# A change to a kernel

A Trainium2 kernel in raw Bass. Each change is traced through the code before it is run; then its result is given, and at the end why.

## The inputs

From the reference program:

~~~python
kernel_name = 'mk_decoder_postln_d2_seqx_r4_80c7e3'
~~~

The reference program's inputs, by name, type and shape:

~~~text
x: float32 [8, 256, 256]
ctx_1024: float32 [8, 120, 256]
L0_attn_kernel: float32 [3, 16, 256, 64]
L0_attn_WO: float32 [1, 1024, 256]
L0_xattn_Wq: float32 [256, 256]
L0_xattn_bq: float32 [256]
L0_xattn_Wk: float32 [256, 256]
L0_xattn_bk: float32 [256]
L0_xattn_Wv: float32 [256, 256]
L0_xattn_bv: float32 [256]
L0_xattn_Wo: float32 [256, 256]
L0_xattn_bo: float32 [256]
L0_ffn_w_gate: float32 [1024, 256]
L0_ffn_w_up: float32 [1024, 256]
L0_ffn_w_down: float32 [256, 1024]
L1_attn_ln1_g: float32 [256]
L1_attn_ln1_b: float32 [256]
L1_attn_ln2_g: float32 [256]
L1_attn_ln2_b: float32 [256]
L1_attn_Wq: float32 [256, 256]
L1_attn_bq: float32 [256]
L1_attn_Wk: float32 [256, 256]
L1_attn_bk: float32 [256]
L1_attn_Wv: float32 [256, 256]
L1_attn_bv: float32 [256]
L1_attn_Wi: float32 [256, 1]
L1_attn_bi: float32 [1]
L1_attn_Wf: float32 [256, 1]
L1_attn_bf: float32 [1]
L1_attn_Wo: float32 [256, 256]
L1_attn_bo: float32 [256]
L1_attn_W1: float32 [256, 768]
L1_attn_b1: float32 [768]
L1_attn_W2: float32 [768, 256]
L1_attn_b2: float32 [256]
L1_xattn_Wq: float32 [256, 256]
L1_xattn_bq: float32 [256]
L1_xattn_Wk1: float32 [256, 256]
L1_xattn_bk1: float32 [256]
L1_xattn_Wk2: float32 [256, 256]
L1_xattn_bk2: float32 [256]
L1_xattn_Wv1: float32 [256, 256]
L1_xattn_bv1: float32 [256]
L1_xattn_Wv2: float32 [256, 256]
L1_xattn_bv2: float32 [256]
L1_xattn_Wo: float32 [256, 256]
L1_xattn_bo: float32 [256]
L1_xattn_g0: float32 [256]
L1_xattn_beta0: float32 [256]
L1_xattn_g1: float32 [256]
L1_xattn_beta1: float32 [256]
L1_ffn_cn_w1: float32 [256, 256]
L1_ffn_cn_b1: float32 [256]
L1_ffn_cn_w2: float32 [256, 128]
L1_ffn_cn_b2: float32 [128]
L1_ffn_cn_w3: float32 [128, 64]
L1_ffn_cn_b3: float32 [64]
L1_ffn_cn_w4: float32 [64, 1]
L1_ffn_cn_b4: float32 [1]
L1_ffn_gc_w1: float32 [256, 128]
L1_ffn_gc_b1: float32 [128]
L1_ffn_gc_w2: float32 [128, 64]
L1_ffn_gc_b2: float32 [64]
L1_ffn_gc_w3: float32 [64, 1]
L1_ffn_gc_b3: float32 [1]
L1_ffn_adaptive_range: float32 [1]
~~~

## The kernel

This version passes the check below. Parts that the changes do not touch are left out, as marked.

~~~python
from contextlib import ExitStack
import concourse.bass as bass
from concourse import mybir
ALU = mybir.AluOpType
ACT = mybir.ActivationFunctionType
AX = mybir.AxisListType
F32 = mybir.dt.float32
BF16 = mybir.dt.bfloat16
P = 128
EPS = 1e-5
MAGIC = 12582912.0
COL_NAMES = ["L0_xattn_bq", "L0_xattn_bk", "L1_attn_ln1_g", "L1_attn_ln1_b", "L1_attn_ln2_g",
# ... lines 13 to 19 left out
    def __init__(self, sem, per, before=0, stride=1):
        self.sem, self.per, self.before, self.stride = sem, per, before, stride
    def rises(self, k):
        return self.before + self.stride * (k - 1) + 1
def first_pass(it):
    return isinstance(it, int) and it == 0
def wait(engine, signal, it, k):
    if signal.rises(k) > 0:
        engine.wait_ge(signal.sem, it * signal.per + signal.rises(k))
# ... lines 29 to 31 left out
def decoder(nc, I, out):
    x, ctx_in = I["x"], I["ctx_1024"]
    B, S, D = x.shape
# ... lines 35 to 37 left out
    KD = D // P
    NB = 2
    NI = B // NB
    T = NB * S // P
    TS = S // P
    N = NB * S
    J = H * DH0 // P
# ... lines 45 to 49 left out
    G3 = I["L1_ffn_cn_w3"].shape[1]
    CYCLES = 3
    NC = NB * M
    W0 = 1.0 / (DH0 * DH0 * H)
    with ExitStack() as es:
        def sb(name, shape, dt=F32):
            return es.enter_context(nc.sbuf_tensor(name, shape, dt))
        def signal(name, per=1):
            return Signal(es.enter_context(nc.semaphore(name)), per)
# ... lines 59 to 65 left out
        def bank(n):
            return PS[:, n, :]
# ... lines 68 to 79 left out
        def view(room, first, parts, shape, dt=F32):
            n = 1
            for d in shape:
                n *= d
            words = n if dt == F32 else n // 2
            flat = room[0:parts, first:first + words]
            flat = flat if dt == F32 else flat.bitcast(dt)
            names = ["abcde"[i] for i in range(len(shape))]
            return flat.rearrange("p (%s) -> p %s" % (" ".join(names), " ".join(names)),
                                  **dict(zip(names[1:], shape[1:])))
        wq0 = sb("wq0", [P, KD, H * DH0])
        wk0 = sb("wk0", [P, KD, H * DH0])
        wv0 = sb("wv0", [P, KD, H * DH0])
        wo0 = sb("wo0", [P, J, D])
# ... lines 94 to 103 left out
        n_w1 = view(late, 7168, P, [KD, D])
        n_w2 = view(late, 7680, P, [KD, G2])
        g_w1 = view(late, 7936, P, [KD, G2])
# ... lines 107 to 112 left out
        col, first = {}, 0
# ... lines 114 to 130 left out
        w_sum = sb("w_sum", [P, 3])
# ... lines 132 to 144 stand in the diff
        k0 = sb("k0", [P, 2, NB, 2, S])
# ... lines 146 to 150 left out
        o0t = view(work, 8192, P, [J, N])
# ... lines 152 to 210 left out
        e1 = view(work, 0, M, [2, HP, 2, S])
# ... lines 212 to 219 stand in the diff
        cpl = sb("cpl", [P, T])
        ncpl = sb("ncpl", [P, T])
# ... lines 222 to 233 stand in the diff
                                               "cols", "rows")}
# ... lines 235 to 238 left out
        small_ready = signal("small_ready")
# ... lines 240 to 245 left out
        w_rounded = signal("w_rounded")
        prep16_turned = signal("prep16_turned")
        prep16_kept = signal("prep16_kept")
        signs_done = signal("signs_done")
        TURNS = ("xa", "x1", "h", "m", "x4", "z0", "c0", "c1", "c2")
        turned, kept = signals("turned", TURNS, NB), signals("turn_kept", TURNS, NB)
        NORMS = ("1", "2", "3", "h", "m", "4", "z0", "z1", "5", "out")
        summed = signals("summed", [n for n in NORMS if n not in ("h", "m", "z0")], NB)
        stats, aggr, var_ready = (signals(n, NORMS, NB) for n in ("stats", "aggr", "var_ready"))
        rstd_ready, shift_ready = signals("rstd_ready", NORMS, NB), signals("shift_ready", NORMS, NB)
# ... lines 256 to 259 left out
        q0_done, k0_done = signal("q0_done", J), signal("k0_done", J)
        q0_kept, k0_kept = signal("q0_kept", J), signal("k0_kept", J)
        U0 = J * NB
# ... lines 263 to 266 left out
        av0_done, o0_kept = signal("av0_done", U0), signal("o0_kept", J)
        y0_done = signal("y0_done", TS)
# ... lines 269 to 303 left out
        GX = NB * KD
        q1_done, q1_kept = signal("q1_done", NB), signal("q1_kept", NB)
        s1_done, m1_done, p1_done = (signal(n, GX * HC) for n in ("s1_done", "m1_done", "p1_done"))
        i1_done, v1p_done, av1_done = (signal(n, 2 * GX) for n in ("i1_done", "v1p_done", "av1_done"))
# ... lines 308 to 311 left out
        x4b_done, z1g_done = signal("x4b_done"), signal("z1g_done", TS)
# ... lines 313 to 348 left out
                sp.dma_start(wo0[e * DH0:(e + 1) * DH0, :, :], wo[e]).then_inc(got["o0"].sem, 16)
# ... lines 350 to 378 left out
        def _(pe):
# ... lines 380 to 399 left out
            def project_rows(it, lhs, weight, kc, width, t, n):
                for k in range(kc):
                    mm = pe.matmul(bank(n)[:, (t % 2) * width:(t % 2 + 1) * width], lhs[:, k, t * P:(t + 1) * P],
                                   weight[:, k, :], start=(k == 0), stop=(k == kc - 1))
                return mm
# ... lines 405 to 434 left out
            def values0(it):
                if first_pass(it):
                    pe.wait_ge(got["v0"].sem, 16 * KD)
                for n in range(2 * T):
                    t, h = n // 2, n % 2
                    if n % (2 * TS) == 0:
                        wait(pe, kept["xa"], it, t // TS + 1)
# ... lines 442 to 459 stand in the diff
                wait(pe, k0_kept, it, j + 1)
# ... lines 461 to 476 left out
            def weigh0(it, u):
# ... lines 478 to 480 left out
                if b == 0:
                    wait(pe, o0_kept, it, j)
                for tt in range(TS):
                    for hh in range(2):
                        mm = pe.matmul(bank(6)[hh * DH0:(hh + 1) * DH0, b * S:(b + 1) * S],
# ... lines 486 to 499 stand in the diff
                    pe.wait_ge(prep_kept.sem, 4)
# ... lines 501 to 505 left out
            def context_feature_major(n, weight, src, done):
# ... lines 507 to 510 left out
                mm.then_inc(done.sem, 1)
            def context_token_major(n, weight, src, done):
# ... lines 513 to 516 left out
                mm.then_inc(done.sem, 1)
# ... lines 518 to 586 left out
            def down(it, t):
# ... lines 588 to 628 left out
            def mlp1(it, u):
                b, c0 = u // (C1 // 2), 2 * (u % (C1 // 2))
# ... lines 631 to 657 left out
            def weigh_1(it, m):
# ... lines 659 to 666 left out
                mm.then_inc(av1_done.sem, 1)
# ... lines 668 to 674 left out
            def out_1(it, b):
# ... lines 676 to 682 stand in the diff
                    else:
                        wait(pe, st_done, it, NB * (r - 1) + b + 1)
                    turn(it, "c%d" % r, xs["5"] if r == 0 else state[:, (r - 1) % 2], b)
                for b in range(NB):
                    wait(pe, kept["c%d" % r], it, b + 1)
# ... lines 688 to 693 stand in the diff
                        mm = pe.matmul(bank(4 + b)[:, 0:S], n_w2[:, k, :], h1[:, k, b * S:(b + 1) * S],
                                       start=(k == 0), stop=(k == KD - 1))
                    mm.then_inc(hh2_done.sem, 1)
                if r == 0:
                    global_net_2(it)
                for b in range(NB):
                    wait(pe, hh2_kept, it, NB * r + b + 1)
                    pe.matmul(bank(4 + b)[0:G3, S:2 * S], n_w3[:, :], h2[:, b * S:(b + 1) * S], start=True, stop=True
                              ).then_inc(hh3_done.sem, 1)
                if r == 0:
                    global_net_3(it)
                for b in range(NB):
                    wait(pe, hh3_kept, it, NB * r + b + 1)
                    for ts in range(TS):
                        t = TS * b + ts
                        mm = pe.matmul(bank(4 + b)[:, ts:ts + 1], h3[:, t * P:(t + 1) * P], n_w4[:, :], start=True, stop=True)
                    mm.then_inc(tf_done.sem, 1)
# ... lines 711 to 715 left out
            def global_net_2(it):
                wait(pe, gg1_kept, it, 1)
                pe.matmul(bank(6)[0:G3, NB:2 * NB], g_w2[:, :], gh1[:, :], start=True, stop=True).then_inc(gg2_done.sem, 1)
# ... lines 719 to 723 left out
            def start0(it):
                wait(pe, x_in, it, 16)
                for b in range(NB):
# ... lines 727 to 740 stand in the diff
                        if first_pass(it):
# ... lines 742 to 749 left out
                    if u == 8:
# ... lines 751 to 757 stand in the diff
                for n in range(UX + 1):
# ... lines 759 to 779 left out
            def layer1(it):
# ... lines 781 to 801 left out
                wait(pe, o1_kept, it, GX - 1)
                turn_normed(it, "z0", xs["z0"], 0)
                weigh_1(it, 2 * GX - 1)
                out_1(it, 0)
# ... lines 806 to 813 stand in the diff
                queries_1(it, b)
            def context_rest(it):
                for kv in range(2):
                    context1(it, kv)
                for kv in range(2):
                    context1_values(it, kv)
# ... lines 820 to 825 stand in the diff
            pe.wait_ge(got["x1"].sem, 16 * 2)
            pe.wait_ge(got["ffn1"].sem, 16 * 7)
            pe.wait_ge(small_ready.sem, N_SMALL)
            with pe.Fori(1, NI) as it:
# ... lines 830 to 844 stand in the diff
                                            scale=scale[:, c:c + 1], bias=bias[:, c:c + 1])
                op.then_inc(kept[name].sem, 1)
            def keep_queries(it, b, n, dst, bias, done, signal_kept):
                wait(act, done, it, b + 1)
# ... lines 849 to 852 left out
            def apply_norm(it, name, src, dst, b):
                wait(act, shift_ready[name], it, b + 1)
                for t in range(TS * b, TS * b + TS):
                    op = act.activation(dst[:, t, :], src(t), ACT.Identity, scale=rstd[:, t:t + 1], bias=nshift[:, t:t + 1])
                op.then_inc(normed[name].sem, 1)
            def of_res(t):
                return res[:, t, :]
            def keep_cross_weights():
                for i, n in enumerate(xw_names):
                    act.wait_ge(prep_turned.sem, i + 1)
                    act.copy(x0w[n][:, :, :].rearrange("p k d -> p (k d)"), bank(7)).then_inc(prep_kept.sem, 1)
            def keep_ffn_weights():
                for i, (n, w) in enumerate((("gate", wg16), ("up", wu16), ("down", wd16))):
                    for g in range(2):
                        u = 2 * i + g
                        act.wait_ge(prep16_turned.sem, u + 1)
                        dst = w[:, g, :] if n != "down" else w[:, 4 * g:4 * g + 4, :].rearrange("p k d -> p (k d)")
                        act.copy(dst, bank16(7)).then_inc(prep16_kept.sem, 1)
            def keep_q0(it, j):
                wait(act, q0_done, it, j + 1)
                act.mul(q0[:, j % 2, :], bank(0), W0).then_inc(q0_kept.sem, 1)
# ... lines 874 to 881 left out
            def keep_e0t(it, u):
                wait(act, t0_done, it, 2 * u + 2)
                act.copy(e0t[:, u % 2, 1, :, :].rearrange("p a b -> p (a b)"), bank(5)).then_inc(t0_kept_a.sem, 1)
            def keep_o0(it, j):
                wait(act, av0_done, it, NB * (j + 1))
                act.copy(o0t[:, j, :], bank(6)).then_inc(o0_kept.sem, 1)
# ... lines 888 to 902 stand in the diff
                    if u >= 2 and u % 2 == 1:
                        keep_o0(it, (u - 2) // 2)
                    if u % 2 == 0 and u // 2 + 1 < J:
# ... lines 906 to 911 stand in the diff
                        wait(act, ctx_turned, it, 1)
                        act.copy(ctxt[:, :, :].rearrange("p k n -> p (k n)"), bank(7)[:, 0:KD * NC]).then_inc(ctx_kept.sem, 1)
                    if u == 14 and first_pass(it):
# ... lines 915 to 922 stand in the diff
                        m = (n - 1) // 2
# ... lines 924 to 936 left out
                def keep_hidden(t):
                    wait(act, hq_turned, it, t + 1)
                    act.copy(hqt[:, t % 2, :, :].rearrange("p c s -> p (c s)"), bank16(4 + t % 2)).then_inc(hq_kept.sem, 1)
                keep_quantized(0)
                for t in range(T):
# ... lines 942 to 951 left out
                    wait(act, hq_turned, it, t - 1)
# ... lines 953 to 958 stand in the diff
            def context_rest(it):
                for kv in range(2):
                    wait(act, k1_done, it, kv + 1)
                    for c in range(KD):
                        op = act.activation(k1[:, kv, c, :], bank(kv)[:, c * NC:(c + 1) * NC], ACT.Identity,
                                            bias=col["L1_xattn_bk%d" % (kv + 1)][:, c:c + 1])
                    op.then_inc(k1_kept.sem, 1)
            def layer1(it):
# ... lines 967 to 976 left out
                for b in range(NB):
# ... lines 978 to 981 left out
                                            bias=bias_t[:, TS * b + tt:TS * b + tt + 1])
# ... lines 983 to 995 stand in the diff
                        wait(act, lm_done, it, u - 1)
# ... lines 997 to 1002 left out
# ... lines 1003 to 1012 stand in the diff
                    if r == 0:
                        wait(act, av1_done, it, m - 1)
# ... lines 1015 to 1019 left out
                    if n == GX // 2 * HC + 9:
                        apply_norm(it, "z0", lambda t: bank(2 + t // 2)[:, (t % 2) * D:(t % 2 + 1) * D], xs["z0"], 0)
# ... lines 1022 to 1030 stand in the diff
                    for b in range(NB):
                        wait(act, hh1_done, it, NB * r + b + 1)
                        for c in range(KD):
                            op = act.activation(h1[:, c, b * S:(b + 1) * S], bank(2 + b)[:, c * S:(c + 1) * S], ACT.Gelu,
                                                bias=col["L1_ffn_cn_b1"][:, c:c + 1])
                        op.then_inc(hh1_kept.sem, 1)
                    if r == 0:
# ... lines 1038 to 1043 stand in the diff
                                       bias=col["L1_ffn_cn_b2"][:, 0:1]).then_inc(hh2_kept.sem, 1)
                    if r == 0:
                        wait(act, gg2_done, it, 1)
                        act.activation(gh2[:, :], bank(6)[0:G3, NB:2 * NB], ACT.Gelu, bias=g_b2[:, 0:1]).then_inc(gg2_kept.sem, 1)
# ... lines 1048 to 1059 left out
            act.dma_start(cols[:, :], I["cols"]).then_inc(got["cols"].sem, 16)
            act.dma_start(n_b3[:, :], I["L1_ffn_cn_b3"].rearrange("(p c) -> p c", c=1)).then_inc(got["cols"].sem, 16)
            act.dma_start(g_b2[:, :], I["L1_ffn_gc_b2"].rearrange("(p c) -> p c", c=1)).then_inc(got["cols"].sem, 16)
            act.dma_start(rows[:, :, :], I["rows"].partition_broadcast(P)).then_inc(got["rows"].sem, 16)
# ... lines 1064 to 1078 stand in the diff
        def _(dve):
            def norm_stats(it, name, src, b):
# ... lines 1081 to 1091 left out
                dve.tensor_scalar(nmean[:, h], mv[:, h, 0], -1.0, None, ALU.mult).then_inc(var_ready[name].sem, 1)
            def norm_summed(it, name, b):
                wait(dve, summed[name], it, b + 1)
                norm_stats(it, name, of(res), b)
            def of(tile):
                return lambda t: tile[:, t, :]
            def halfbank(first, hf):
                return bank(first + hf).rearrange("p (t d) -> p t d", t=2)
            def pair(tile, hf):
                return tile[:, 2 * hf:2 * hf + 2, :]
# ... lines 1102 to 1113 left out
            def round_weight(i, n, step):
                flat = wn[n][:, :, :].rearrange("p a b -> p (a b)")
                if step == 0:
                    dve.wait_ge(w_scaled.sem, 2)
                    dve.tensor_scalar(flat, flat, w_scale[:, i:i + 1], MAGIC, ALU.mult, ALU.add).then_inc(w_rounding.sem, 1)
# ... lines 1119 to 1121 left out
                else:
                    dve.wait_ge(w_rounding.sem, 2 * i + 2)
                    dve.tensor_scalar(wn16[n][:, :], flat, -1.0, None, ALU.max).then_inc(w_rounded.sem, 1)
            def keep_k0(it, j):
                wait(dve, k0_done, it, j + 1)
                for hh in range(2):
                    rows = slice(hh * DH0, (hh + 1) * DH0)
                    op = dve.tensor_copy(k0[rows, j % 2, :, hh, :], bank(1)[rows, :].rearrange("p (b s) -> p b s", b=NB))
                op.then_inc(k0_kept.sem, 1)
# ... lines 1131 to 1139 left out
            def keep_e0t(it, u):
# ... lines 1141 to 1161 stand in the diff
                    if first_pass(it):
                        if 2 <= u < 5:
                            sum_weight(u - 2, ("gate", "up", "down")[u - 2])
# ... lines 1165 to 1180 left out
                    if u == 8:
                        wait(dve, vx_done, it, 1)
                        for b in range(NB):
                            op = dve.tensor_tensor(vxp[:, b, :, ::2, :],
                                                   bank(7)[0:M, b * D:(b + 1) * D].rearrange("p (a e d) -> p a e d", e=2, d=DH),
                                                   row["L0_xattn_bv"][0:M, :].rearrange("p (a e d) -> p a e d", e=2, d=DH), ALU.add)
# ... lines 1187 to 1193 stand in the diff
                    wait(dve, xb_done, it, 1)
                    dve.tensor_tensor(pair(res, b), halfbank(4, b), pair(xb, b), ALU.add).then_inc(summed["2"].sem, 1)
                    norm_summed(it, "2", b)
# ... lines 1197 to 1238 left out
                for t in range(T):
# ... lines 1240 to 1256 left out
                    dve.tensor_scalar(hscale[:, one], hinv[:, one], 127.0, None, ALU.mult).then_inc(h_scale.sem, 1)
# ... lines 1258 to 1263 stand in the diff
                    for t in range(TS * b, TS * b + TS):
                        op = dve.scalar_tensor_tensor(out=res[:, t, :], in0=bank(6 + b)[:, (t % 2) * D:(t % 2 + 1) * D],
                                                      scalar=down_scale[:, t:t + 1], in1=xs["2"][:, t, :],
                                                      op0=ALU.mult, op1=ALU.add)
                    op.then_inc(summed["3"].sem, 1)
# ... lines 1269 to 1273 left out
            def context_rest(it):
                for kv in range(2):
                    wait(dve, v1_done, it, kv + 1)
                    for b in range(NB):
                        op = dve.tensor_tensor(v1[:, kv, b, :], bank(2 + kv)[0:M, b * D:(b + 1) * D],
                                               row["L1_xattn_bv%d" % (kv + 1)][0:M, :], ALU.add)
                    op.then_inc(v1_kept.sem, 1)
            def layer1(it):
                wait(dve, fi_done, it, NB)
                dve.tensor_tensor(z_fi[:, :, :], bank(6)[:, 0:2 * T].rearrange("p (t e) -> p t e", e=2),
                                  bfi[:, :].unsqueeze(1).to_broadcast([P, T, 2]), ALU.add).then_inc(fi_z.sem, 1)
                wait(dve, fi_z, it, 1)
                dve.scalar_tensor_tensor(out=za_fi[:, :, :], in0=z_fi[:, :, :], scalar=-1.0, in1=z_fi[:, :, :],
                                         op0=ALU.mult, op1=ALU.max).then_inc(fi_abs.sem, 1)
# ... lines 1288 to 1340 left out
                def scale_values(m):
# ... lines 1342 to 1346 left out
                    wait(dve, av1_done, it, m - 1)
# ... lines 1348 to 1352 left out
                def keep_o1(g):
                    b, c = g // KD, g % KD
                    wait(dve, av1_done, it, 2 * g + 2)
# ... lines 1356 to 1360 left out
                for n in range(GX * HC):
                    m, par, r = n // HP, n // HP % 2, n % HP
                    wait(dve, s1_done, it, n + 1)
                    if r == 0:
# ... lines 1365 to 1371 stand in the diff
                    if n == GX // 2 * HC + 7:
                        stats_z0(0)
# ... lines 1374 to 1380 stand in the diff
                    wait(dve, out0_done, it, b + 1)
# ... lines 1382 to 1394 stand in the diff
                                      ).then_inc(x5_signed.sem, 1)
                for r in range(CYCLES):
                    if r == 0:
                        wait(dve, kept["c0"], it, NB)
# ... lines 1399 to 1405 left out
                        dve.tensor_scalar(base[:, :], gth[:, :], reach7[:, 0:1], 0.1, ALU.mult, ALU.add)
# ... lines 1407 to 1412 stand in the diff
                        h = slice(TS * b, TS * b + TS)
                        wait(dve, tf_tanh, it, NB * r + b + 1)
                        dve.tensor_scalar(cpl[:, h], tf[:, h], reach3[:, 0:1], base[:, b:b + 1], ALU.mult, ALU.add)
# ... lines 1416 to 1424 left out
                for b in range(NB):
# ... lines 1426 to 1429 left out
                    dve.scalar_tensor_tensor(out=pair(res, b)[:, :, 64:128], in0=start[:, :, 64:128], scalar=-1.0,
                                             in1=final[:, :, 64:128], op0=ALU.mult, op1=ALU.subtract
                                             ).then_inc(summed["out"].sem, 1)
# ... lines 1433 to 1437 left out
            dve.wait_ge(got["cols"].sem, 16 * N_COLS)
            dve.wait_ge(got["rows"].sem, 16 * N_ROWS)
            for dst, src, f in ((half_b4, b4, 0.5), (half_gb3, gb3, 0.5), (reach3, reach, 0.3), (reach7, reach, 0.7),
# ... lines 1441 to 1457 stand in the diff
        def _(pool):
            def pause(k):
                pool.tensor_tensor(pool_pause[:, k % 2:k % 2 + 1], minus_half[:, 0:1], minus_half[:, 0:1], ALU.add)
            def rstd_of(it, name, b):
                h = slice(TS * b, TS * b + TS)
                wait(pool, var_ready[name], it, b + 1)
                pool.tensor_tensor(rstd[:, h], var[:, h], minus_half[:, h], ALU.pow).then_inc(rstd_ready[name].sem, 1)
                wait(pool, rstd_ready[name], it, b + 1)
                pool.tensor_tensor(nshift[:, h], nmean[:, h], rstd[:, h], ALU.mult).then_inc(shift_ready[name].sem, 1)
# ... lines 1467 to 1473 stand in the diff
                    for st in range(TS):
                        for hh in range(2):
# ... lines 1476 to 1481 stand in the diff
                    pause(m)
                    for h in range(HC):
                        op = pool.tensor_scalar(kxm[:, m % 2, h, :], kx[:, c, b * M:(b + 1) * M],
                                                head_mask[:, h:h + 1], 1.0, ALU.mult, ALU.mult)
                    op.then_inc(kxm_done.sem, 1)
                wait(pool, av0_done, it, U0)
                wait(pool, kx_kept, it, 1)
                mask_x(0)
                mask_x(1)
                rstds_of(it, "1")
                wait(pool, normed["1"], it, NB)
                wait(pool, y0_done, it, TS)
                pool.tensor_tensor(xb[:, :, :], xs["1"][:, :, :], row["L0_xattn_bo"][:, :].unsqueeze(1).to_broadcast([P, T, D]),
                                   ALU.add).then_inc(xb_done.sem, 1)
                mask_x(2)
                mask_x(3)
                for n in ("2", "3", "h"):
                    rstds_of(it, n)
            def layer1(it):
# ... lines 1501 to 1516 left out
                pool.tensor_tensor(xb1[:, :, :], xs["4"][:, :, :], row["L1_xattn_beta1"][:, :].unsqueeze(1).to_broadcast([P, T, D]),
                                   ALU.add).then_inc(x4b_done.sem, 1)
                mask_1(2)
                mask_1(3)
                for b in range(NB):
                    rstd_of(it, "z0", b)
                    wait(pool, normed["z0"], it, b + 1)
                    h = slice(TS * b, TS * b + TS)
                    pool.tensor_tensor(aff[:, h, :], xs["z0"][:, h, :],
                                       row["L1_xattn_g0"][:, :].unsqueeze(1).to_broadcast([P, TS, D]), ALU.mult
                                       ).then_inc(z0g_done.sem, 1)
                    wait(pool, z0g_done, it, b + 1)
# ... lines 1529 to 1535 stand in the diff
            pool.memset(upto[:, :], 1.0).then_inc(filled.sem, 1)
# ... lines 1537 to 1560 left out
            pool.wait_ge(const_ready.sem, N_CONST)
# ... lines 1562 to 1569 stand in the diff
        "L1_attn_ln1_g", "L1_attn_ln1_b", "L1_attn_ln2_g", "L1_attn_ln2_b", "L1_attn_Wv", "L1_attn_bv",
# ... lines 1571 to 1598 left out
~~~

## The check

Each version is built for the chip and then run in the instruction-level simulator with its race detector on. The run must end, and the outputs must be finite and agree with the reference within bounds. A version can fail by a data race, a semaphore race, a deadlock, NaN or inf, wrong values, a read of memory that it has not written, or a refusal by the build. The simulator fills memory that was never written with NaN and refuses most reads of bytes that still belong to an earlier tile.

## Change 1, to the kernel above

~~~diff
--- before.py
+++ after.py
@@ -132,13 +132,15 @@
         xa = sb("xa", [P, T, D])
         ctx = sb("ctx", [M, NB, D])
         x3_room, xh_room, x5_room = sb("x3_room", [P, T * D]), sb("xh_room", [P, T * D]), sb("x5_room", [P, T * D])
-        xs = {n: sb("x_" + n, [P, T, D]) for n in ("1", "2")}
+        x1_room = sb("x1_room", [P, T * D])
+        xs = {"1": view(x1_room, 0, P, [T, D]), "2": sb("x_2", [P, T, D])}
         xs["m"] = xs["z0"] = xs["z1"] = xs["1"]
         xs["4"] = xs["2"]
         xs["3"], xs["h"], xs["5"] = (view(r, 0, P, [T, D]) for r in (x3_room, xh_room, x5_room))
         y = xs["5"]
         res = sb("res", [P, T, D])
         turned_a = sb("turned_a", [P, KD, N])
+        turned_x = view(x3_room, 0, P, [KD, N])
         work = sb("work", [P, 14016])
         v0 = view(work, 0, P, [T, H * DH0])
         q0 = view(work, 12288, P, [2, N])
@@ -212,8 +214,8 @@
         v1p = sb("v1p", [M, 2, HP, 2, 2, DH])
         o1 = view(work, 9984, P, [KD, N])
         aff = gated
-        state = view(work, 0, P, [2, T, D])
-        h1 = view(work, 2048, P, [KD, N])
+        state = view(work, 4096, P, [2, T, D])
+        h1 = view(work, 6144, P, [KD, N])
         h2 = view(work, 9984, P, [N])
         h3 = view(work, 9984 + N, G3, [N])
         tf = sb("tf", [P, T])
@@ -222,12 +224,12 @@
         gsum = sb("gsum", [P, KD, NB])
         gh1 = sb("gh1", [P, NB])
         gh2 = sb("gh2", [G3, NB])
-        gh2w = view(work, 3072, G3, [NB, P])
+        gh2w = view(work, 7168, G3, [NB, P])
         gth = sb("gth", [P, NB])
         base, nbase = sb("base", [P, NB]), sb("nbase", [P, NB])
         x0n = {n: view(late, 6144 + 512 * i, P, [KD, D]) for i, n in enumerate(xw_names)}
         wn = {"gate": view(late, 0, P, [C0, D]), "up": view(late, 2048, P, [C0, D]), "down": view(late, 4096, P, [KD, F0])}
-        wn16 = {n: view(r, 0, P, [2048], BF16) for n, r in zip(("gate", "up", "down"), (x3_room, xh_room, x5_room))}
+        wn16 = {n: view(r, 0, P, [2048], BF16) for n, r in zip(("gate", "up", "down"), (x1_room, xh_room, x5_room))}
         x_in = signal("x_in", 16)
         ctx_in_s = signal("ctx_in", 16)
         got = {n: signal("got_" + n) for n in ("v0", "qk0", "o0", "x0", "ffn0", "ctx", "attn1", "x1", "ffn1",
@@ -442,18 +444,18 @@
                     if n >= 2:
                         wait(pe, (v0_kept_a, v0_kept_v)[n % 2], it, n // 2)
                     for k in range(KD):
-                        mm = pe.matmul(bank(2 + n % 2), turned_a[:, k, t * P:(t + 1) * P],
+                        mm = pe.matmul(bank(2 + n % 2), turned_x[:, k, t * P:(t + 1) * P],
                                        wv0[:, k, h * 512:(h + 1) * 512], start=(k == 0), stop=(k == KD - 1))
                     mm.then_inc(v0_done.sem, 1)
-            def project0(it, j):
+            def project0(it, j, kind):
                 if first_pass(it) and j == 0:
                     pe.wait_ge(got["qk0"].sem, 16 * 2 * KD)
-                for b, w, done, kept in ((0, wq0, q0_done, q0_kept), (1, wk0, k0_done, k0_kept)):
-                    wait(pe, kept, it, j)
-                    for k in range(KD):
-                        mm = pe.matmul(bank(b), w[:, k, j * P:(j + 1) * P], turned_a[:, k, :],
-                                       start=(k == 0), stop=(k == KD - 1))
-                    mm.then_inc(done.sem, 1)
+                w, done, read = ((wq0, q0_done, q0_kept), (wk0, k0_done, k0_kept))[kind]
+                wait(pe, read, it, j)
+                for k in range(KD):
+                    mm = pe.matmul(bank(kind), w[:, k, j * P:(j + 1) * P], turned_x[:, k, :],
+                                   start=(k == 0), stop=(k == KD - 1))
+                mm.then_inc(done.sem, 1)
             def scores0(it, u):
                 j, b = u // NB, u % NB
                 wait(pe, q0_kept, it, j + 1)
@@ -486,14 +488,19 @@
                                        v0[:, TS * b + tt, (2 * j + hh) * DH0:(2 * j + hh + 1) * DH0],
                                        e0t[:, u % 2, hh, tt, :], start=(tt == 0), stop=(tt == TS - 1))
                 mm.then_inc(av0_done.sem, 1)
-            def out0(it):
-                if first_pass(it):
-                    pe.wait_ge(got["o0"].sem, 16 * 2)
-                wait(pe, o0_kept, it, J)
-                for t in range(T):
-                    mm = project_rows(it, o0t, wo0, J, D, t, 2 + t // 2)
-                    if t % 2:
-                        mm.then_inc(y0_done.sem, 1)
+            def out0(it, t, lo, hi):
+                if t == 0 and lo == 0:
+                    if first_pass(it):
+                        pe.wait_ge(got["o0"].sem, 16 * 2)
+                    wait(pe, q0_kept, it, J)
+                    wait(pe, k0_kept, it, J)
+                if t == 0:
+                    wait(pe, o0_kept, it, hi)
+                for j in range(lo, hi):
+                    mm = pe.matmul(bank(t // 2)[:, (t % 2) * D:(t % 2 + 1) * D], o0t[:, j, t * P:(t + 1) * P], wo0[:, j, :],
+                                   start=(j == 0), stop=(j == J - 1))
+                if t % 2 and hi == J:
+                    mm.then_inc(y0_done.sem, 1)
             def turn_context(it):
                 wait(pe, ctx_in_s, it, 16)
                 if first_pass(it):
@@ -676,7 +683,7 @@
                 wait(pe, kept["z0"], it, b + 1)
                 wait(pe, p1_done, it, GX * HC - 3 + b)
                 project_batch(it, turned_a, c_w["Wo"], KD, b, 4 + b).then_inc(y5_done.sem, 1)
-            def coupling_net(it, r):
+            def coupling_net(it, r, then=None):
                 for b in range(NB):
                     if r == 0:
                         wait(pe, x5_signed, it, b + 1)
@@ -688,6 +695,9 @@
                     project_columns(n_w1, b, 2 + b, turned_a).then_inc(hh1_done.sem, 1)
                 if r == 0:
                     global_net_1(it)
+                if then is not None:
+                    for kind in range(2):
+                        project0(then, 0, kind)
                 for b in range(NB):
                     wait(pe, hh1_kept, it, NB * r + b + 1)
                     for k in range(KD):
@@ -727,14 +737,15 @@
                     turn(it, "xa", xa, b)
                 values0(it)
             def layer0(it):
-                project0(it, 0)
                 for u in range(U0 + 2):
                     if u < U0:
                         scores0(it, u)
+                    if u // 2 + 1 < J:
+                        project0(it, u // 2 + 1, u % 2)
                     if u >= 2:
                         weigh0(it, u - 2)
-                    if u % 2 == 0 and u // 2 + 1 < J:
-                        project0(it, u // 2 + 1)
+                    if u in (U0 - 1, U0 + 1):
+                        out0(it, u - (U0 - 1), 0, J - 2)
                     if 1 <= u <= U0:
                         turn0(it, u - 1)
                     if u == 2:
@@ -751,7 +762,8 @@
                         context0_values(it)
                     if u == 14 and first_pass(it):
                         turn_ffn_weights()
-                out0(it)
+                for t in range(T):
+                    out0(it, t, (J - 2, 0)[t % 2], J)
                 for b in range(NB):
                     turn_normed(it, "x1", xs["1"], b)
                     queries_x(it, b)
@@ -806,8 +818,9 @@
                 turn_back(it, 1)
                 turn_normed(it, "z0", xs["z0"], 1)
                 out_1(it, 1)
+            def layer1_ffn(it, then=None):
                 for r in range(CYCLES):
-                    coupling_net(it, r)
+                    coupling_net(it, r, then if r == CYCLES - 1 else None)
             def turn_x4(it, b):
                 wait(pe, normed["4"], it, b + 1)
                 turn(it, "x4", xs["4"], b)
@@ -820,6 +833,8 @@
             pe.wait_ge(const_ready.sem, N_CONST)
             pe.wait_ge(zeroed.sem, N_ZEROED)
             start0(0)
+            for kind in range(2):
+                project0(0, 0, kind)
             layer0(0)
             pe.wait_ge(got["ctx"].sem, 16 * 4)
             pe.wait_ge(got["attn1"].sem, 16 * (4 + 2 * KD))
@@ -830,15 +845,18 @@
                 context_rest(it - 1)
                 layer1(it - 1)
                 start0(it)
+                layer1_ffn(it - 1, then=it)
                 layer0(it)
             context_rest(NI - 1)
             layer1(NI - 1)
+            layer1_ffn(NI - 1)
         @blk.scalar
         def _(act):
             def keep(it, name, b, scale=None, bias=None):
                 wait(act, turned[name], it, b + 1)
                 if scale is None:
-                    op = act.copy(turned_a[:, :, b * S:(b + 1) * S], bank(b).rearrange("p (c s) -> p c s", c=KD))
+                    dst = turned_x if name == "xa" else turned_a
+                    op = act.copy(dst[:, :, b * S:(b + 1) * S], bank(b).rearrange("p (c s) -> p c s", c=KD))
                 else:
                     for c in range(KD):
                         op = act.activation(turned_a[:, c, b * S:(b + 1) * S], bank(b)[:, c * S:(c + 1) * S], ACT.Identity,
@@ -888,15 +906,17 @@
             def start0(it, last=None):
                 for b in range(NB):
                     keep(it, "xa", b)
-                if last is not None:
-                    wait(act, summed["out"], last, NB)
                 for t in range(T):
                     wait(act, v0_done, it, 2 * t + 1)
+                    if last is not None and t == 0:
+                        wait(act, av1_done, last, 2 * GX)
                     act.copy(v0[:, t, 0:512], bank(2)).then_inc(v0_kept_a.sem, 1)
-                    if last is not None and t in (1, 2):
-                        apply_norm(last, "out", of_res, y, t - 1)
-            def layer0(it):
-                keep_q0(it, 0)
+                    if last is not None:
+                        norm_before_ffn(last, t)
+            def norm_before_ffn(it, n):
+                name = ("z1", "5")[n // 2]
+                apply_norm(it, name, of_res, xs[name], n % 2)
+            def layer0(it, last=None):
                 for u in range(U0 + 2):
                     if u < U0:
                         exp0(it, u)
@@ -906,6 +926,8 @@
                         keep_q0(it, u // 2 + 1)
                     if 1 <= u <= U0:
                         keep_e0t(it, u - 1)
+                    if last is not None and u in (4, 5):
+                        apply_norm(last, "out", of_res, y, u - 4)
                     if u == 2 and first_pass(it):
                         keep_cross_weights()
                     if u == 4:
@@ -915,8 +937,8 @@
                         keep_ffn_weights()
                 for b in range(NB):
                     apply_norm(it, "1", of_res, xs["1"], b)
-                for b in range(NB):
                     keep(it, "x1", b)
+                for b in range(NB):
                     keep_queries(it, b, 6 + b, qx, col["L0_xattn_bq"], qx_done, qx_kept)
                 for n in range(UX + 1):
                     if n >= 1:
@@ -953,6 +975,7 @@
                     act.activation(hq[:, t % 2, :], hid[:, t % 2, :], ACT.Identity, bias=minus_magic[:, 0:1]
                                    ).then_inc(h_q.sem, 1)
                 keep_hidden(T - 1)
+                context_rest(it)
                 for n in ("3", "h"):
                     for b in range(NB):
                         apply_norm(it, n, of_res if n == "3" else (lambda t: xs["3"][:, t, :]), xs[n], b)
@@ -983,13 +1006,13 @@
                     op.then_inc(decay_done.sem, 1)
                 for b in range(NB):
                     apply_norm(it, "m", of_res, xs["m"], b)
+                    keep(it, "m", b, col["L1_attn_ln2_g"], col["L1_attn_ln2_b"])
                 def square(u):
                     b, c0 = u // (C1 // 2), 2 * (u % (C1 // 2))
                     wait(act, lm_done, it, u + 1)
                     act.activation(mt[:, c0:c0 + 2, b * S:(b + 1) * S], lm[:, u % 2, :].rearrange("p (c s) -> p c s", c=2),
                                    ACT.Square).then_inc(mt_done.sem, 1)
                 for b in range(NB):
-                    keep(it, "m", b, col["L1_attn_ln2_g"], col["L1_attn_ln2_b"])
                     for u in range(C1 // 2 * b, C1 // 2 * (b + 1)):
                         c0 = 2 * (u % (C1 // 2))
                         wait(act, z1_done, it, u + 1)
@@ -1003,10 +1026,13 @@
                 square(C1 - 1)
                 for b in range(NB):
                     apply_norm(it, "4", of_res, xs["4"], b)
+                    if b == 0:
+                        keep(it, "x4", 0)
                 for n in range(GX * HC):
                     if n in (0, 3):
                         b = n // 3
-                        keep(it, "x4", b)
+                        if b:
+                            keep(it, "x4", b)
                         keep_queries(it, b, 2 + b, q1, col["L1_xattn_bq"], q1_done, q1_kept)
                     m, par, r = n // HP, n // HP % 2, n % HP
                     wait(act, m1_done, it, n + 1)
@@ -1022,9 +1048,7 @@
                 keep(it, "z0", 0, col["L1_xattn_g0"], col["L1_xattn_beta0"])
                 apply_norm(it, "z0", lambda t: bank(2 + t // 2)[:, (t % 2) * D:(t % 2 + 1) * D], xs["z0"], 1)
                 keep(it, "z0", 1, col["L1_xattn_g0"], col["L1_xattn_beta0"])
-                for n in ("z1", "5"):
-                    for b in range(NB):
-                        apply_norm(it, n, of_res, xs[n], b)
+            def layer1_ffn(it, then=None):
                 for r in range(CYCLES):
                     for b in range(NB):
                         keep(it, "c%d" % r, b)
@@ -1038,6 +1062,8 @@
                         wait(act, gg1_done, it, 1)
                         act.activation(gh1[:, :], bank(6)[:, 0:NB], ACT.Gelu, scale=1.0 / S, bias=col["L1_ffn_gc_b1"][:, 0:1]
                                        ).then_inc(gg1_kept.sem, 1)
+                    if then is not None and r == CYCLES - 1:
+                        keep_q0(then, 0)
                     for b in range(NB):
                         wait(act, hh2_done, it, NB * r + b + 1)
                         act.activation(h2[:, b * S:(b + 1) * S], bank(4 + b)[:, 0:S], ACT.Gelu,
@@ -1064,15 +1090,18 @@
             act.dma_start(scalars[:, :], I["scalars"].partition_broadcast(P)).then_inc(got["rows"].sem, 16)
             act.wait_ge(got["cols"].sem, 16 * N_COLS)
             start0(0)
+            keep_q0(0, 0)
             layer0(0)
             act.wait_ge(small_ready.sem, N_SMALL)
             with act.Fori(1, NI) as it:
-                context_rest(it - 1)
                 layer1(it - 1)
                 start0(it, it - 1)
-                layer0(it)
-            context_rest(NI - 1)
+                layer1_ffn(it - 1, then=it)
+                layer0(it, last=it - 1)
             layer1(NI - 1)
+            for n in range(2 * NB):
+                norm_before_ffn(NI - 1, n)
+            layer1_ffn(NI - 1)
             for b in range(NB):
                 apply_norm(NI - 1, "out", of_res, y, b)
         @blk.vector
@@ -1141,21 +1170,22 @@
                 wait(dve, t0_done, it, 2 * u + 1)
                 dve.tensor_copy(e0t[:, u % 2, 0, :, :].rearrange("p a b -> p (a b)"), bank(4)).then_inc(t0_kept_v.sem, 1)
             def start0(it, last=None):
-                if last is not None:
-                    wait(dve, summed["out"], last, NB)
                 for t in range(T):
+                    if last is not None:
+                        sum_before_ffn(last, t)
                     wait(dve, v0_done, it, 2 * t + 2)
+                    if last is not None and t == 0:
+                        wait(dve, av1_done, last, 2 * GX)
                     dve.tensor_copy(v0[:, t, 512:1024], bank(3)).then_inc(v0_kept_v.sem, 1)
-                    if last is not None and t < NB:
-                        norm_summed(last, "out", t)
-            def layer0(it):
-                keep_k0(it, 0)
+            def layer0(it, last=None):
                 for u in range(U0 + 2):
                     if 1 <= u <= U0:
                         inverse0(it, u - 1)
                     if u < U0:
                         max0(it, u)
-                    if u % 2 == 0 and u // 2 + 1 < J:
+                    if last is not None and u in (3, 4):
+                        norm_summed(last, "out", u - 3)
+                    if u % 2 == 1 and u // 2 + 1 < J:
                         keep_k0(it, u // 2 + 1)
                     if 1 <= u <= U0:
                         keep_e0t(it, u - 1)
@@ -1187,7 +1217,7 @@
                         op.then_inc(vx_kept.sem, 1)
                 for b in range(NB):
                     wait(dve, y0_done, it, b + 1)
-                    dve.tensor_tensor(pair(res, b), halfbank(2, b), pair(xa, b), ALU.add).then_inc(summed["1"].sem, 1)
+                    dve.tensor_tensor(pair(res, b), halfbank(0, b), pair(xa, b), ALU.add).then_inc(summed["1"].sem, 1)
                     norm_summed(it, "1", b)
                 def sum_2(b):
                     wait(dve, yx_done, it, b + 1)
@@ -1258,6 +1288,10 @@
                     wait(dve, h_scale, it, t + 1)
                     dve.tensor_scalar(hid[:, t % 2, :], hid[:, t % 2, :], hscale[:, one], MAGIC, ALU.mult, ALU.add
                                       ).then_inc(h_tmp.sem, 1)
+                if first_pass(it):
+                    dve.wait_ge(got["ffn1"].sem, 16 * 7)
+                    dve.tensor_scalar(n_w1[64:128, 0, :], n_w1[64:128, 0, :], -1.0, None, ALU.mult).then_inc(small_ready.sem, 1)
+                    dve.tensor_scalar(g_w1[64:128, 0, :], g_w1[64:128, 0, :], -1.0, None, ALU.mult).then_inc(small_ready.sem, 1)
                 wait(dve, h_down, it, T)
                 for b in range(NB):
                     wait(dve, y3_done, it, b + 1)
@@ -1365,7 +1399,7 @@
                         wait(dve, p1_done, it, HP * (m - 1))
                     dve.tensor_reduce(nmax1[:, par, r, :], bank(4 + n % 4)[0:M, :].rearrange("p (v s) -> p v s", v=2), AX.X,
                                       ALU.max, negate=True).then_inc(m1_done.sem, 1)
-                    if r == 2 and m:
+                    if r == 1 and m:
                         scale_values(m - 1)
                     if r == 0 and par == 1 and m > 1:
                         keep_o1(m // 2 - 1)
@@ -1374,7 +1408,9 @@
                 scale_values(2 * GX - 1)
                 keep_o1(GX - 1)
                 stats_z0(1)
-                for b in range(NB):
+            def sum_before_ffn(it, n):
+                b = n % NB
+                if n < NB:
                     wait(dve, y5_done, it, b + 1)
                     dve.tensor_tensor(pair(res, b), halfbank(4, b), broad(row["L1_xattn_bo"]), ALU.add).then_inc(y5_biased.sem, 1)
                     wait(dve, y5_biased, it, b + 1)
@@ -1382,13 +1418,14 @@
                     dve.scalar_tensor_tensor(out=pair(res, b), in0=pair(res, b), scalar=0.0, in1=pair(aff, b),
                                              op0=ALU.max, op1=ALU.add).then_inc(summed["z1"].sem, 1)
                     norm_summed(it, "z1", b)
-                wait(dve, x4b_done, it, 1)
-                for b in range(NB):
+                else:
+                    wait(dve, x4b_done, it, 1)
                     wait(dve, normed["z1"], it, b + 1)
                     dve.tensor_tensor(pair(aff, b), pair(xs["z1"], b), broad(row["L1_xattn_g1"]), ALU.mult).then_inc(z1g_done.sem, 1)
                     wait(dve, z1g_done, it, b + 1)
                     dve.tensor_tensor(pair(res, b), pair(aff, b), pair(xb1, b), ALU.add).then_inc(summed["5"].sem, 1)
                     norm_summed(it, "5", b)
+            def layer1_ffn(it, then=None):
                 for b in range(NB):
                     wait(dve, normed["5"], it, b + 1)
                     dve.tensor_scalar(pair(xs["5"], b)[:, :, 64:128], pair(xs["5"], b)[:, :, 64:128], -1.0, None, ALU.mult
@@ -1407,6 +1444,8 @@
                         dve.tensor_scalar(nbase[:, :], gth[:, :], nreach7[:, 0:1], -0.1, ALU.mult, ALU.add
                                           ).then_inc(base_done.sem, 1)
                         wait(dve, base_done, it, 1)
+                    if then is not None and r == CYCLES - 1:
+                        keep_k0(then, 0)
                     old = xs["5"] if r == 0 else state[:, (r - 1) % 2]
                     new = state[:, r % 2]
                     for b in range(NB):
@@ -1441,17 +1480,19 @@
                                 (nreach3, reach, -0.3), (nreach7, reach, -0.7)):
                 dve.tensor_scalar(dst[:, :], src[:, :], f, None, ALU.mult).then_inc(small_ready.sem, 1)
             start0(0)
+            keep_k0(0, 0)
             layer0(0)
-            dve.wait_ge(got["ffn1"].sem, 16 * 7)
-            dve.tensor_scalar(n_w1[64:128, 0, :], n_w1[64:128, 0, :], -1.0, None, ALU.mult).then_inc(small_ready.sem, 1)
-            dve.tensor_scalar(g_w1[64:128, 0, :], g_w1[64:128, 0, :], -1.0, None, ALU.mult).then_inc(small_ready.sem, 1)
             with dve.Fori(1, NI) as it:
                 context_rest(it - 1)
                 layer1(it - 1)
                 start0(it, it - 1)
-                layer0(it)
+                layer1_ffn(it - 1, then=it)
+                layer0(it, last=it - 1)
             context_rest(NI - 1)
             layer1(NI - 1)
+            for n in range(2 * NB):
+                sum_before_ffn(NI - 1, n)
+            layer1_ffn(NI - 1)
             for b in range(NB):
                 norm_summed(NI - 1, "out", b)
         @blk.gpsimd
@@ -1467,7 +1508,7 @@
             def rstds_of(it, name):
                 for b in range(NB):
                     rstd_of(it, name, b)
-            def layer0(it):
+            def layer0(it, last=None):
                 for u in range(U0):
                     wait(pool, i0_done, it, u + 1)
                     pause(u)
@@ -1476,6 +1517,8 @@
                             op = pool.tensor_scalar(e0[:, u % 2, st, hh, :], e0[:, u % 2, st, hh, :],
                                                     inv0[:, u % 2, st, hh:hh + 1], 1.0, ALU.mult, ALU.mult)
                     op.then_inc(n0_done.sem, 1)
+                    if last is not None and u in (3, 4):
+                        rstd_of(last, "out", u - 3)
                 def mask_x(m):
                     b, c = m // KD, m % KD
                     wait(pool, sx_done, it, TS * (m - 1))
@@ -1529,7 +1572,7 @@
                     pool.tensor_tensor(aff[:, h, :], aff[:, h, :],
                                        row["L1_xattn_beta0"][:, :].unsqueeze(1).to_broadcast([P, TS, D]), ALU.add
                                        ).then_inc(out0_done.sem, 1)
-                for n in ("z1", "5", "out"):
+                for n in ("z1", "5"):
                     rstds_of(it, n)
             pool.memset(ident[:, :], 0.0).then_inc(filled.sem, 1)
             pool.memset(ident16[:, :], 0.0).then_inc(filled.sem, 1)
@@ -1562,8 +1605,9 @@
             layer0(0)
             with pool.Fori(1, NI) as it:
                 layer1(it - 1)
-                layer0(it)
+                layer0(it, last=it - 1)
             layer1(NI - 1)
+            rstds_of(NI - 1, "out")
 _INS = ["x", "ctx_1024", "L0_attn_kernel", "L0_attn_WO",
         "L0_xattn_Wq", "L0_xattn_bq", "L0_xattn_Wk", "L0_xattn_bk", "L0_xattn_Wv", "L0_xattn_bv", "L0_xattn_Wo", "L0_xattn_bo",
         "L0_ffn_w_gate", "L0_ffn_w_up", "L0_ffn_w_down",
~~~

### Trace

**Step 1. Hunks in order.**
- `x_1` becomes a view of `x1_room`; `turned_x` is new, a view of `x3_room`.
- `state`, `h1` and `gh2w` move to `work` 4096, 6144 and 7168. `wn16["gate"]` moves to `x1_room`.
- PE: `values0` and `project0` read `turned_x`. `project0` does one kind per call, q into bank 0 and k into bank 1.
- PE: `out0` is split by t and j and uses banks 0 and 1. `coupling_net` gets `then`. `layer1_ffn` is split off and follows `start0(it)`.
- ACT: `keep` writes `turned_x` for xa. Norms z1 and 5 run inside `start0`, and "out" runs inside `layer0` at u=4,5. `context_rest` moves into `layer0`. Keeps of x1, m and x4 move earlier, and `keep_q0(then, 0)` sits in r=2.
- DVE: `sum_before_ffn` runs in `start0`, "out" statistics run at u=3,4, and `keep_k0` runs at odd u. y0 is read from banks 0,1, the n_w1/g_w1 negation moves into `layer0`, and `scale_values` runs at r=1.
- Pool: "out" rstd runs at u=3,4.

**Step 2. Shapes.** The bank slices give N=512, S=256, TS=2, T=4, D=256, KD=2, J=8, U0=16. `x1_room` is 1024 words. `wn16` is 2048 bf16, also 1024 words, and `turned_x` is 2x512=1024. All fit. `view` supplies the new names, and growth is nil.

**Step 3. Is `x3_room` free when xa is kept?** ACT reaches `start0(it)` after all of its `layer1(it-1)`, including `apply_norm(it, "4")` for both b, which waits on statistics behind the attention residuals. In `layer0(it)`, `xs["3"]` is written after the u loop, behind the y0 and y3 chains, while the last `turned_x` read is `project0` j=7 at u=13. On the first pass `wn16["gate"]` no longer shares this room. Its new room, `x1_room`, is overwritten by norm "1" only after ACT passes `keep_ffn_weights` at u=14, whose `prep16_turned` waits cover PE's reads.

**Step 4. `work` overlaps.** `v0` takes 0..4096. `start0(it)` now fills it before the FFN of it-1, hence state 4096..6144, h1 6144..7168 and gh2w 7168..7424, all outside v0. `e1` at word 0 is still read by `weigh_1`. Both v0 writers add `wait(..., av1_done, last, 2 * GX)` before t=0, covering it. h2 and h3 (9984..11008) lie in `o0t` (8192..12288), whose first write in `layer0(it)` follows PE's last h3 read in PE order. `q0` at 12288 is clear of every printed FFN buffer. The homes of `gated`, `e0` and `e0t` are left out. If e0 shares words with state, `exp0` follows `max0`, which DVE runs after the "out" sum.

**Step 5. Bank reuse in the start0/FFN interleave.** `turn` xa writes bank b. PE has already waited `kept["z0"]`, so z0's keep of that bank is over. `values0` uses banks 2,3, and ACT's z0 norm precedes that keep. y5 in banks 4,5 is read at DVE t=0,1, while hh2 writes there only after x5_signed.

Does hh1 overwrite bank 2 before ACT copies v0 t=3? x5_signed for b=0 rests on norm "5" at ACT t=2, before that copy, which looks bad. But `coupling_net` performs both turns first and so waits x5_signed 2. That rests on norm "5" b=1 at ACT t=3, after the copy. DVE's t=3 copy also precedes x5_signed in its own queue. Ordered.

**Step 6. Start0 waits.** DVE t=0 sums z1 b=0, pool makes its rstd, and ACT t=0 applies it. t=1 does b=1. DVE t=2 waits normed z1 1, given by ACT t=0. ACT t=2 needs v0_done 5, that is PE n=4, which waits `v0_kept_a` 2, given by ACT t=1. DVE t=3 mirrors this. Pool's order z1 0, z1 1, 5 0, 5 1 agrees. No cycle appears.

**Step 7. Early project0.** In r=2 PE has waited both `kept["c2"]`, so banks 0,1 are free. With k=0, `rises(0)`=0 and no wait is emitted, which that earlier wait makes harmless. ACT takes `keep_q0(then, 0)` after h1 and before h2; PE issues it after hh1 and before hh2. DVE takes `keep_k0(then, 0)` before `tf_tanh`. These orders agree, and on the first pass all three make their explicit calls after `start0(0)`.

In `layer0`, j=1 is q at u=0 and k at u=1. j=7 is u=12 and u=13. ACT keeps q at even u and DVE keeps k at odd u, each after its work for scores u. `scores0` u=2j waits both.

**Step 8. out0 accumulation.** At u=15, t=0 opens bank 0 after q0_kept 8, k0_kept 8 and o0_kept 6. `keep_o0(5)` is ACT u=13, so the last wait can be met. At u=17, t=2 opens bank 1.

After the loop t=0 finishes j=6,7 behind o0_kept 8; then t=1 runs j=0..7 in bank 0, t=2 finishes, and t=3 runs. The Trainium skill's PSUM page says a starting matmul clears the written-bits of the whole bank on the quadrants it writes. t=1's start comes after t=0's last add, and t=3's after t=2's, so no open sum is lost. y0_done fires at t=1 and t=3, and DVE reads `halfbank(0, b)`. x1's turn into bank b waits normed "1" b, which follows that read.

**Step 9. "out" inside layer0.** DVE gives statistics b=0 at u=3 and b=1 at u=4. Pool's rstd 0 follows n0 u=3, needing `inverse0(3)` at DVE u=4, which needs ACT's exp u=3. ACT applies b=0 at u=4, after exp u=4. Pool's rstd 1 needs `inverse0(4)` at DVE u=5, which needs exp u=4; ACT's apply at u=5 can be met. `res` is rewritten only after y0_done, which needs ACT u=17.

**Step 10. context_rest on ACT.** It waits k1_done before norms "3" and "h". PE's producer follows `layer0(it)` and, at first, `small_ready`. DVE supplies that count before its h_down wait, using hidden rows whose ACT half precedes `context_rest`. PE turns h only in layer 1, so no printed wait makes PE need norm 3 first. The sp waits before the ffn1 loads are left out.

**Step 11. Earlier keeps.** For x1 and x4, PE turns b=0 on normed b=0 alone, so ACT's b=0 keep can finish before b=1 is normalised. For m, ACT now keeps b=1 before consuming any z1. That needs PE to turn m for b=1 without first waiting on z1 consumption. PE's order in lines 781 to 801 is left out, so this stays open.

**Step 12. scale_values at r=1.** Its visible wait is av1_done m-1. ACT already waits the same count at r=0, and `keep_o1` at r=0 for odd m waits 2(m//2-1)+2=m-1. So no later event is required.

**Step 13. Weighing.** No printed line yields a failure. The riskiest new access is v0 written over e1 ahead of the FFN, closed by `wait(act, av1_done, last, 2 * GX)` and its DVE twin. What remains is a possible deadlock at the m keep and overlaps in unseen views. The forecast is a pass.

Verdict before the run: it passes the check (chance of passing: 77 in 100).

### Result

The version deadlocked.

~~~text
DeadlockException: Deadlock detected!
simulate(): machine quiescent with 24 timeline(s) still parked — deadlock:
  Core 0: ACT waits for PE, PE waits for ACT.
  The program has branches, so an instruction said to be still to come may never run.
  Core 0: ACT is stuck at I-3979 (TensorCopy, kernel.py:859): turned (Sem128) is 14 and must be >= 19. PE I-1107 (Matmult, kernel.py:386) adds 1 on each pass of its loop, and PE is stuck in that loop at I-1649; 31 more instructions would add to it.
  Core 0: PE is stuck at I-1649 (Matmult, kernel.py:447): turn_kept (Sem129) is 12 and must be >= 19. ACT I-3644 (Activation, kernel.py:862) adds 1 on each pass of its loop, an
~~~

## Trying a fix

ACT waits at the `xa` copy for `turned` 19 and has 14; PE waits in `values0` for `turn_kept` 19 and has 12. The message is cut after that. These numbers fit one semaphore per family: nine `TURNS` times `NB` = 2 make 18 per pass, so `xa` of `it` = 1 needs 18 + 1. Six groups, `xa` to `z0`, have given 12, and the new `xa` turns make 14. The missing six of `c0` to `c2` now come after `start0(it)`, because the change split off `layer1_ffn`. Swapping positions cannot serve: the last pass has no following `xa`. A repair can count `xa` apart, in both families. The norm families need no such mending: "out" of `it - 1` still precedes "1" of `it`.

~~~diff
--- before.py
+++ after.py
@@ -251,5 +251,6 @@
         signs_done = signal("signs_done")
         TURNS = ("xa", "x1", "h", "m", "x4", "z0", "c0", "c1", "c2")
-        turned, kept = signals("turned", TURNS, NB), signals("turn_kept", TURNS, NB)
+        turned, kept = signals("turned", TURNS[1:], NB), signals("turn_kept", TURNS[1:], NB)
+        turned["xa"], kept["xa"] = signal("turned_xa", NB), signal("turn_kept_xa", NB)
         NORMS = ("1", "2", "3", "h", "m", "4", "z0", "z1", "5", "out")
         summed = signals("summed", [n for n in NORMS if n not in ("h", "m", "z0")], NB)
~~~

`xa` of `it` = 1 then needs counts 3 and 4 of its own semaphores, which its own turns and keeps supply. The other eight names keep their order, 16 per pass, in the last pass too. Two semaphores are added, and the total is not printed, so the limit on semaphores is a risk. The left-out body of `signals` likely returns a dictionary. The FFN after `start0` has not yet run and may hide a race. Chance of passing: 77 in 100.

The patched version passed the check.

The pass confirms that counting `xa` apart removes the deadlock, and that the two added semaphores fit. It does not test the norm counters alone, and the patched version was not run on a chip. The patch cures the fault and adds no order: `start0(it)` still precedes `layer1_ffn(it - 1, then=it)`. It gives up two semaphores. That `signals` returns a dictionary was a guess at left-out lines.

## Why change 1 failed

A target of `it * signal.per + signal.rises(k)` on a shared counter holds only while every name takes its steps in the order of `TURNS`, with all steps of one pass before those of the next. The rule comes from `wait` and `rises`. That the names of a family share one semaphore is read from the counts in the message, since the body of `signals` is left out. Before the change `start0(it)` followed the whole of `layer1(it - 1)`, the coupling cycles included, so c2 of one pass always came before xa of the next. A chip would hang too: the skill's debugging page lists unsatisfiable semaphore waits as a cause of hangs.

The trace in hindsight. Step 6 went wrong. It followed "ACT t=2 needs v0_done 5" and closed with "No cycle appears", but never put a number on the waits that come before it, on `turned["xa"]` and `kept["xa"]`. Step 1 listed hunks but no semaphores, though the diff moves xa's place in the order of these counters.

Steps 3 and 5 took xa's keep as reached, but for `it` = 1 ACT never gets past the wait in front of that keep. PE's two xa turns were issued, and neither keep was made. Step 13 said "No printed line yields a failure", while `TURNS`, `wait` and the order of calls in the Fori body, all printed, point to one. The deadlock it left open was placed at the m keep of step 11; pass 0 got past that keep, and the patched version passes with it unchanged. The same check on `NORMS` holds: "out" at u=4,5 still precedes the next "1".

To carry over. When a change reorders stages that count on one semaphore, within a pass or across passes, write out the order of names on every counter they share and compute each wait's target against the increments issued by then.
